# A change to a kernel

A Trainium2 kernel in raw Bass. Each change is traced through the code before it is run; then its result is given, and at the end why.

## The kernel

This version passes the check below. Parts that the changes do not touch are left out, as marked.

~~~python
import math
from contextlib import ExitStack
import concourse.bass as bass
from concourse import mybir
from concourse.alu_op_type import AluOpType as ALU
F32 = mybir.dt.float32
U32 = mybir.dt.uint32
I32 = mybir.dt.int32
ACT = mybir.ActivationFunctionType
AX = mybir.AxisListType.X
P = 128
LN_EPS = 1e-5
TOP_K = 8
NOWHERE = 1 << 15
GONE = -3.0e38
BANKS = 8
RING = 4
ORDER_A = [
    (0, "pre", "ctxT", "dve"), (1, "post", "va1", "dve"), (2, "pre", "k0", "act"), (2, "post", "wo", "dve"),
    (4, "pre", "k1", "act"), (4, "pre", "xT", "dve"), (5, "pre", "q", "act"), (5, "post", "lnT", "dve"),
    (6, "post", "h_in", "act"), (7, "pre", "v2", "dve"), (8, "post", "gate_f", "act"), (9, "own", "r0", "act"),
    (11, "post", "gate_g", "act"), (12, "own", "va0", "dve"), (13, "own", "r1", "act"), (15, "pre", "v01", "dve"),
# ... lines 23 to 29 stand in the diff
    (9, "pre", "k3", "dve"), (9, "own", "r1", "act"), (10, "pre", "k5", "act"), (10, "own", "va1", "dve"),
    (10, "own", "r2", "act"), (12, "pre", "q0", "act"), (12, "pre", "v00", "dve"), (12, "pre", "v01", "act"),
    (13, "post", "rank", "dve"), (13, "own", "r3", "act"), (14, "post", "shared_down", "dve"),
    (14, "pre", "v02", "act"), (15, "pre", "k6", "dve"), (15, "pre", "q1", "act"), (15, "own", "va2", "dve"),
    (15, "pre", "k7", "act"),
]
def wait(eng, sem, value):
    if isinstance(value, int) and value <= 0:
        return
    eng.wait_ge(sem, value)
# ... lines 40 to 59 left out
class Lanes:
    def __init__(self, order, n_seq):
        self.order, self.n_seq = order, n_seq
        self.lane = {name: lane for _, _, name, lane in order}
        self.n = {(lane, k): sum(x[1] == k and x[3] == lane for x in order)
                  for lane in set(self.lane.values()) for k in ("pre", "post", "own")}
    def before(self, i, name):
        lane = self.lane[name]
        pre, post, own = (self.n[lane, k] for k in ("pre", "post", "own"))
# ... lines 69 to 79 left out
        for _, kind, x, of in self.order:
# ... lines 81 to 89 left out
    def run(self, hooks, i, h, par, first=False, last=False):
# ... lines 91 to 99 left out
def walk(eng, n_seq, body):
    body(0, 0, True, False)
    body(1, 1, False, False)
    with eng.Fori(1, n_seq // 2 - 1) as pair:
        body(pair * 2, 0, False, False)
        body(pair * 2 + 1, 1, False, False)
    body(n_seq - 2, 0, False, False)
    body(n_seq - 1, 1, False, True)
# ... lines 108 to 114 left out
    NB, NQ, _ = t["x"].shape
    E = t["L1_ffn_W_up"].shape[0]
# ... lines 117 to 119 left out
def allocate(nc, es, t):
    def sb(name, shape):
        return es.enter_context(nc.sbuf_tensor(name, shape, F32))
    NB, NQ, D = t["x"].shape
    H = 16
    INNER = t["L1_xattn_Wq"].shape[1]
    E = t["L1_ffn_W_up"].shape[0]
    CC = D // P
    w = dict(
        ident=sb("ident", [P, P]),
# ... lines 130 to 145 left out
def allocate_a(nc, es, t):
    def sb(name, shape):
        return es.enter_context(nc.sbuf_tensor(name, shape, F32))
    NB, NQ, D = t["x"].shape
    CC = D // P
# ... lines 151 to 161 left out
def setup(nc, t, w, bank):
    NB, NQ, D = t["x"].shape
    H, CC = 16, D // P
    DK0 = D // H
    E = t["L1_ffn_W_up"].shape[0]
    with ExitStack() as es:
        def sb(name, shape):
            return es.enter_context(nc.sbuf_tensor(name, shape, F32))
        def sem(name):
            return es.enter_context(nc.semaphore(name))
# ... lines 172 to 184 left out
        loads = [
# ... lines 186 to 199 left out
        with nc.Block() as block:
# ... lines 201 to 208 left out
            def _(pool):
                ident = w["ident"]
# ... lines 211 to 230 left out
            def _(pe):
# ... lines 232 to 238 left out
                ident = w["ident"]
# ... lines 240 to 254 left out
            def _(dve):
# ... lines 256 to 274 left out
                nc.vector.tensor_scalar(w["half"][:, 1:2], rows_i[:, 2:3], float(DK0) ** -0.5, None, ALU.mult).then_inc(halved, 1)
                dve.wait_ge(halved, 4)
                nc.vector.tensor_scalar(w["half"][:, 0:1], w["half"][:, 1:2], -1.0, float(DK0) ** -0.5, ALU.mult, ALU.add).then_inc(halved, 1)
                dve.wait_ge(halved, 5)
                for e in range(2):
                    nc.vector.tensor_scalar(w["bq0h"][:, e, :], w["bq0"][:], w["half"][:, e:e + 1], None, ALU.mult).then_inc(scaled, 1)
                dve.wait_ge(state, 1)
                for c in range(CC):
                    nc.vector.tensor_scalar(w["cT"][:, c, :], w["cT"][:, c, :], in_c[:, c:c + 1], None, ALU.add).then_inc(scaled, 1)
# ... lines 284 to 290 stand in the diff
    H, CC = 16, D // P
    DK = D // H
    KEYS = key_chunks(NK)
    KC = len(KEYS)
    NT = H // 4
    NV = 2
    assert D == 2 * P and ctx.shape[2] == P and DK == 16
# ... lines 298 to 300 left out
    ident, g_tanh = w["ident"], w["g_tanh"]
    LEAD = 4
    RING = 8
# ... lines 304 to 307 left out
    def loads(j, par):
        return (j - par) * 8 + 16
# ... lines 310 to 321 left out
    for one, other in (("ctxT", "k0"), ("ctxT", "k1"), ("ctxT", "v01"), ("ctxT", "v2"), ("xT", "q"), ("va1", "wo"), ("wo", "lnT"),
                       ("lnT", "gate_f"), ("lnT", "gate_i"), ("lnT", "gate_g"), ("lnT", "h_in")):
        assert place(one) < place(other)
    last_post = later("gate_f", "gate_i", "gate_g", "h_in")
    with ExitStack() as es:
        def sb(name, shape):
            return es.enter_context(nc.sbuf_tensor(f"{name}_0", shape, F32))
        def sem(name):
            return es.enter_context(nc.semaphore(f"{name}_0"))
        kT = [sb(f"kT{n}", [P, CC, NK]) for n in range(2)]
        qT = [sb(f"qT{n}", [P, CC, 2, NQ]) for n in range(2)]
        ctxn = [sb(f"ctxn{n}", [P, KC, P]) for n in range(2)]
        ctxT = sb("ctxT", [P, NK])
# ... lines 335 to 337 left out
        xln, x1ln = sb("xln", [NQ, D]), sb("x1ln", [NQ, D])
        xT, x1T = sb("xT", [P, CC, NQ]), sb("x1T", [P, CC, NQ])
        stage = sb("stage", [NQ, 2 * D])
        E = t["L1_ffn_W_up"].shape[0]
# ... lines 342 to 346 left out
        prob = sb("prob", [NQ, RING, KC * P])
        pT = sb("pT", [P, PT_RING, KC * NQ])
        oT = [sb(f"oT{n}", [P, NV, NQ]) for n in range(2)]
        stats, spare = sb("stats", [NQ, 2, 16]), sb("spare", [NQ, 2])
        nmax, rsum, rinv = sb("nmax", [NQ, 4]), sb("rsum", [NQ, 2, H]), sb("rinv", [NQ, H])
# ... lines 352 to 358 stand in the diff
        lane_full, lane_free = ({lane: sem(f"{lane}_lane_{a}") for lane in lane_bank} for a in ("full", "free"))
        x_stats, x_rstd, x_normed, xres_ready = sem("x_stats"), sem("x_rstd"), sem("x_normed"), sem("xres_ready")
        y_stats, y_rstd, y_normed = sem("y_stats"), sem("y_rstd"), sem("y_normed")
# ... lines 362 to 366 left out
        def freed(eng, j, name):
            wait(eng, lane_free[uses.lane[name]], uses.out(j, name))
        with nc.Block() as block:
            @block.sync
            def _(sp):
                def load(j, par):
                    wait(sp, x_normed, j - 1)
                    wait(sp, xres_ready, j - 1)
                    sp.dma_start(xt[par][:], seq(x, j)).then_inc(x_in[par], 16)
                    freed(sp, j - 2, "ctxT")
                    whole = NK // P * P
                    rows = ctx[bass.ds(j, 1)].rearrange("o k d -> (o k) d")
                    sp.dma_start(ctxn[par][:, :KC - 1, :], rows[:whole].rearrange("(c p) d -> p c d", p=P)).then_inc(ctx_in[par], 16)
                    sp.dma_start(ctxn[par][:NK - whole, KC - 1, :], rows[whole:]).then_inc(ctx_in[par], 16)
# ... lines 381 to 386 stand in the diff
                layer1_weights = [
                    (w["wk1"][:], t["L1_xattn_Wk"]), (w["wv1"][:], t["L1_xattn_Wv"]), (w["wq1"][:], t["L1_xattn_Wq"].rearrange(chunked, p=P)),
# ... lines 389 to 391 left out
                for dst, src in layer1_weights:
                    sp.dma_start(dst, src).then_inc(weights_in, 16)
                def clear(row):
                    sp.dma_start(rows_d[bass.ds(row, P), :], nowhere[:]).then_inc(cleared, 16)
# ... lines 396 to 411 stand in the diff
                def scores(i, par, g):
                    wait(pe, exped, H * i + 4 * g)
                    if g == 0:
                        freed(pe, i, later("q", "k0"))
                    elif g == 2:
                        freed(pe, i, "k1")
                    for r in range(4):
                        rows = slice(32 * r, 32 * r + 32)
# ... lines 420 to 428 left out
                def lane(name, n):
                    wait(pe, lane_free[uses.lane[name]], n)
                    return lane_bank[uses.lane[name]]
                def left(mm, name):
                    mm.then_inc(lane_full[uses.lane[name]], 1)
# ... lines 434 to 447 left out
                def transposed(name, src, ready):
                    def f(j, par, n):
                        misc = lane(name, n)
                        pe.wait_ge(ready, j + 1)
                        for c in range(CC):
                            mm = pe.transpose(misc[:, c * NQ:(c + 1) * NQ], src[:, c * P:(c + 1) * P], ident[:NQ, :NQ])
                        left(mm, name)
                    return f
# ... lines 456 to 463 left out
                def ctx_transposed(j, par, n):
                    misc = lane("ctxT", n)
                    pe.wait_ge(ctx_in[par], 2 * loads(j, par))
                    for c, (k, size) in enumerate(KEYS):
                        mm = pe.transpose(misc[:, k:k + size], ctxn[par][:size, c, :], ident[:size, :size])
                    left(mm, "ctxT")
# ... lines 470 to 475 left out
                def v(name, cs):
                    def f(j, par, n):
                        misc = lane(name, n)
                        for a, c in enumerate(cs):
                            k, size = KEYS[c]
# ... lines 481 to 490 left out
                def wo(p, par, n):
# ... lines 492 to 526 left out
                def body(i, par, first, last):
                    for g in range(NT):
                        n = 4 * g
                        turn(i, n)
                        turn(i, n + 1)
                        uses.run(hooks, i, n, par, first, last)
                        next_scores(i, par, g, last)
                        uses.run(hooks, i, n + 1, par, first, last)
                        turn(i, n + 2)
                        turn(i, n + 3)
                        uses.run(hooks, i, n + 2, par, first, last)
                        uses.run(hooks, i, n + 3, par, first, last)
# ... lines 539 to 546 left out
            def full(eng, lane, n):
                eng.wait_ge(lane_full[lane], n + 1)
                return lane_bank[lane]
# ... lines 550 to 552 left out
            def _(act):
# ... lines 554 to 608 left out
                def body(i, par, first, last):
                    for g in range(NT):
                        n = 4 * g
                        keep_turned(i, n)
                        uses.run(hooks, i, n, par, first, last)
                        keep_turned(i, n + 1)
                        uses.run(hooks, i, n + 1, par, first, last)
                        next_exponentials(i, par, n, last)
                        keep_turned(i, n + 2)
                        next_exponentials(i, par, n + 1, last)
                        uses.run(hooks, i, n + 2, par, first, last)
                        next_exponentials(i, par, n + 2, last)
                        next_exponentials(i, par, n + 3, last)
                        uses.run(hooks, i, n + 3, par, first, last)
# ... lines 623 to 626 left out
            def _(dve):
# ... lines 628 to 631 left out
                def keep_turned(i, n):
                    dve.wait_ge(turned, H * i + n + 1)
                    room_in_pT(dve, i, n)
                    nc.vector.tensor_copy(pT[:, n % PT_RING, :], pt_bank[n % 2][:, :KC * NQ]).then_inc(kept_dve, 1)
# ... lines 636 to 643 left out
                def normalise(v):
                    def f(i, par, n):
                        misc = full(dve, "dve", n)
                        freed(dve, i, f"r{v}")
                        nc.vector.tensor_tensor(oT[par][:, v, :], misc[:, :NQ], rT[:, v, :], ALU.mult).then_inc(lane_free["dve"], 1)
# ... lines 649 to 658 left out
                def moments_x(j, par):
                    dve.wait_ge(x_in[par], loads(j, par))
# ... lines 661 to 663 left out
                def moments_y(p):
                    freed(dve, p, "wo")
                    moments(stage[:, 0:D], stats[:, 1, :], p, y_stats)
                def norm_y(p):
                    norm(stage[:, 0:D], x1ln, stats[:, 1, :], p, y_rstd, y_normed)
                def keep_xT(j, par, n):
                    misc = full(dve, "dve", n)
# ... lines 671 to 676 stand in the diff
                        misc = full(dve, "dve", n)
                        if isinstance(j, int) and j == 0:
                            dve.wait_ge(padded, 2)
                        wait(dve, lane_full["dve"], uses.out(j - 2, "va1"))
                        for a, c in enumerate(cs):
                            size = KEYS[c][1]
# ... lines 683 to 687 left out
                        ins.then_inc(lane_free["dve"], 1)
                    return f
                def residual(p, par, n):
                    misc = full(dve, "dve", n)
                    dve.wait_ge(xres_ready, p + 1)
                    wait(dve, stored, 16 * p)
                    nc.vector.scalar_tensor_tensor(out=stage[:, 0:D], in0=misc[:NQ, :D], scalar=g_tanh[:NQ, 0:1],
                                                   in1=xres[par][:], op0=ALU.mult, op1=ALU.add).then_inc(lane_free["dve"], 1)
                def keep_lnT(p, par, n):
                    misc = full(dve, "dve", n)
                    nc.vector.tensor_copy(flat(x1T[:]), misc[:, :CC * NQ]).then_inc(lane_free["dve"], 1)
# ... lines 699 to 737 left out
                def body(i, par, first, last):
                    for g in range(NT):
                        n = 4 * g
                        uses.run(hooks, i, n, par, first, last)
                        parts(i, n, par, first, last)
                        next_maximum(i, par, n, last)
                        next_maximum(i, par, n + 1, last)
                        uses.run(hooks, i, n + 1, par, first, last)
                        parts(i, n + 1, par, first, last)
                        keep_turned(i, n + 3)
                        next_maximum(i, par, n + 2, last)
                        next_maximum(i, par, n + 3, last)
                        uses.run(hooks, i, n + 2, par, first, last)
                        parts(i, n + 2, par, first, last)
                        uses.run(hooks, i, n + 3, par, first, last)
                        parts(i, n + 3, par, first, last)
# ... lines 754 to 767 left out
            def _(pool):
# ... lines 769 to 771 left out
                def before(j, par):
                    power(stats[:, 0, :], j, x_stats, x_rstd)
                    pool.wait_ge(x_in[par], loads(j, par))
# ... lines 775 to 778 left out
                nc.gpsimd.memset(prob[:, :, NK:], 0.0).then_inc(padded, 1)
# ... lines 780 to 785 left out
                def body(i, par, first, last):
                    if not last:
                        before(i + 1, 1 - par)
                    if first:
                        pool.wait_ge(nowhere_made, 2)
                        pool.wait_ge(rows_known, 2)
                        for n in range(9):
                            nc.gpsimd.indirect_dma_start(rows_d, bass.IndirectOffsetOnAxis(ap=by_pool[:, n:n + 1], axis=0),
                                                         nowhere[:], None).then_inc(cleared_by_pool, 16)
                    if not first:
                        power(stats[:, 1, :], i - 1, y_stats, y_rstd)
# ... lines 797 to 803 stand in the diff
    H, CC = 16, D // P
    DK = t["L1_xattn_Wq"].shape[1] // H
    PAIRS = H * DK // P
    KEYS = key_chunks(NK)
    KC = len(KEYS)
    E = t["L1_ffn_W_up"].shape[0]
# ... lines 810 to 815 left out
    ident, g_tanh = w["ident"], w["g_tanh"]
    RING = 8
# ... lines 818 to 821 left out
    def loads(j, par):
        return (j - par) * 8 + 16
    def kept_by_dve(n):
        return n % 4 in DVE_KEEPS
    def place(name):
# ... lines 827 to 835 stand in the diff
        each = len(DVE_KEEPS) * NT
        return each * i + mine, (H - each) * i + n - mine
    with ExitStack() as es:
        def sb(name, shape):
            return es.enter_context(nc.sbuf_tensor(f"{name}_1", shape, F32))
        def sem(name):
            return es.enter_context(nc.semaphore(f"{name}_1"))
        in_wup = pieces(wup)
# ... lines 844 to 855 stand in the diff
        xT, x1T = sb("xT", [P, CC, NQ]), sb("x1T", [P, CC, NQ])
        stage, x3 = sb("stage", [NQ, D]), sb("x3", [NQ, D])
        pT = sb("pT", [P, PT_RING, KC * NQ])
        oT = [sb(f"oT{n}", [P, PAIRS, NQ]) for n in range(2)]
# ... lines 860 to 868 left out
        rows = sb("rows", [NQ, TOP_K, D + 2])
        rows_last = flat(pT[:])[:NQ, :TOP_K * (D + 2)].rearrange("q (k d) -> q k d", k=TOP_K)
        ids_last, slot_w_last = in_wq([NQ, TOP_K]).bitcast(U32), in_wq([NQ, TOP_K])
        CAP, N = experts_shape(t)
# ... lines 873 to 882 left out
        x_in, ctx_in = ([sem(f"{a}{n}") for n in range(2)] for a in ("x_in", "ctx_in"))
# ... lines 884 to 887 left out
        lane_full, lane_free = ({lane: sem(f"{lane}_lane_{a}") for lane in lane_bank} for a in ("full", "free"))
        x_stats, x_rstd, x_normed, xres_ready = sem("x_stats"), sem("x_rstd"), sem("x_normed"), sem("xres_ready")
        y_stats, y_rstd, y_normed = sem("y_stats"), sem("y_rstd"), sem("y_normed")
# ... lines 891 to 899 left out
        def freed(eng, j, name):
            wait(eng, lane_free[uses.lane[name]], uses.out(j, name))
        def all_freed(eng, j, *names):
            for of in lane_bank:
                mine = [name for name in names if uses.lane[name] == of]
                if mine:
                    freed(eng, j, later(*mine))
        with nc.Block(no_gpsimd_drain=True) as block:
            @block.sync
            def _(sp):
                def load(j, par):
# ... lines 911 to 921 stand in the diff
                load(0, 0)
                load(1, 1)
                for e in range(0, E, 8):
                    sp.dma_start(wdn[:, e:e + 8, :], t["L1_ffn_W_down"][e:e + 8].rearrange("e p d -> p e d")).then_inc(wdn_in, 16)
                def body(i, par, first, last):
                    if not (isinstance(i, int) and i + 2 >= NB):
                        load(i + 2, par)
                    if not first and not last:
                        store(i - 1)
                walk(nc.sync, NB, body)
                def experts_up(group):
                    e = 16 * group
                    for c in range(CC):
                        sp.dma_start(wup[:, e:e + 16, c * P:(c + 1) * P],
                                     t["L1_ffn_W_up"][e:e + 16, c * P:(c + 1) * P, :].rearrange("e p f -> p e f")).then_inc(wup_in, 16)
# ... lines 937 to 943 left out
                sp.wait_ge(lane_full["dve"], uses.out(NB - 1, "va3"))
                experts_up(3)
                sp.wait_ge(made, N_TABLE)
                sp.dma_start(table_d.rearrange("(c p) k -> p c k", p=P), tab).then_inc(tab_out, 16)
                sp.wait_ge(tab_out, 16)
                sp.dma_start(table, table_d.rearrange("(o n) k -> o (n k)", o=1)).then_inc(tab_in, 16)
# ... lines 950 to 955 left out
            def _(pe):
# ... lines 957 to 971 left out
                def lane(name, n):
                    wait(pe, lane_free[uses.lane[name]], n)
                    return lane_bank[uses.lane[name]]
                def other_lane(name, j, before):
                    if uses.lane[before] != uses.lane[name]:
                        freed(pe, j, before)
                def left(mm, name):
                    mm.then_inc(lane_full[uses.lane[name]], 1)
                def values(g):
                    def f(i, par, n):
# ... lines 982 to 990 left out
                        left(mm, f"va{g}")
                    return f
                def transposed(name, src, ready):
                    def f(j, par, n):
                        misc = lane(name, n)
                        pe.wait_ge(ready, j + 1)
                        for c in range(CC):
# ... lines 998 to 1009 stand in the diff
                        other_lane(f"q{g}", j, "xT")
                        for a in range(4):
                            p = 4 * g + a
                            for c in range(CC):
                                mm = pe.matmul(misc[:, a * NQ:(a + 1) * NQ], w["wq1"][:, c, p * P:(p + 1) * P], xT[:, c, :],
                                               start=(c == 0), stop=(c == CC - 1))
                        left(mm, f"q{g}")
                    return f
# ... lines 1018 to 1031 stand in the diff
                        left(mm, f"v{half}{c}")
                    return f
                def inverse(g):
# ... lines 1035 to 1041 left out
                def wo(p, par, n):
# ... lines 1043 to 1046 left out
                def router(p, par, n):
# ... lines 1048 to 1051 left out
                def rank(p, par, n):
# ... lines 1053 to 1058 left out
                def shared_up(p, par, n):
                    misc = lane("shared_up", n)
                    other_lane("shared_up", p, "lnT")
                    for c in range(CC):
                        mm = pe.matmul(misc[:, :NQ], w["sup"][:, c, :], x1T[:, c, :], start=(c == 0), stop=(c == CC - 1))
                    left(mm, "shared_up")
                def shared_down(p, par, n):
                    misc = lane("shared_down", n)
# ... lines 1067 to 1073 stand in the diff
                hooks |= {f"va{g}": values(g) for g in range(NT)}
                uses.run(hooks, -1, None, 1, first=True)
                pe.wait_ge(prob_padded, 1)
# ... lines 1077 to 1082 left out
                def body(i, par, first, last):
                    for g in range(NT):
                        n = 4 * g
                        uses.run(hooks, i, n, par, first, last)
                        next_scores(i, par, g, last)
                        uses.run(hooks, i, n + 1, par, first, last)
                        turn(i, n)
                        turn(i, n + 1)
                        uses.run(hooks, i, n + 2, par, first, last)
                        turn(i, n + 2)
                        turn(i, n + 3)
                        uses.run(hooks, i, n + 3, par, first, last)
                for i in range(NB):
                    body(i, i % 2, i == 0, i == NB - 1)
                def count():
                    pe.wait_ge(exped, H * NB)
                    pe.matmul(bank[0][:, :E], w["ones"][:NQ, :], w["chosen"][:], start=True, stop=False)
                    pe.matmul(bank[0][:, :E], w["ones"][:NQ, :], rt[:, 4, :], start=False, stop=True).then_inc(counted, 1)
# ... lines 1101 to 1113 left out
            def full(eng, lane, n):
                eng.wait_ge(lane_full[lane], n + 1)
                return lane_bank[lane]
# ... lines 1117 to 1124 left out
            def _(act):
# ... lines 1126 to 1190 left out
                def body(i, par, first, last):
                    for g in range(NT):
                        n = 4 * g
                        tanhs(i, n, last)
                        uses.run(hooks, i, n, par, first, last)
                        next_exponentials(i, par, n, last)
                        tanhs(i, n + 1, last)
                        uses.run(hooks, i, n + 1, par, first, last)
                        keep_turned(i, n)
                        keep_turned(i, n + 1)
                        next_exponentials(i, par, n + 1, last)
                        tanhs(i, n + 2, last)
                        uses.run(hooks, i, n + 2, par, first, last)
                        next_exponentials(i, par, n + 2, last)
                        next_exponentials(i, par, n + 3, last)
                        tanhs(i, n + 3, last)
                        uses.run(hooks, i, n + 3, par, first, last)
                        keep_turned(i, n + 2)
                        keep_turned(i, n + 3)
# ... lines 1210 to 1213 left out
            def _(dve):
# ... lines 1215 to 1230 left out
                def normalise(g):
                    def f(i, par, n):
                        misc = full(dve, "dve", n)
                        freed(dve, i, f"r{g}")
                        nc.vector.tensor_tensor(flat(oT[par][:, 2 * g:2 * g + 2, :]), misc[:, :2 * NQ], rT[:, g % 2, :],
                                                ALU.mult).then_inc(lane_free["dve"], 1)
# ... lines 1237 to 1246 left out
                def h_sum(j, par):
                    dve.wait_ge(x_in[par], loads(j, par))
# ... lines 1249 to 1257 left out
                def norm_x(j, par):
                    norm(xt[par][:, 0:D], xln, stats[:, 0, :], j, x_rstd, x_normed)
                def moments_y(p):
                    freed(dve, p, "wo")
                    moments(stage[:], stats[:, 1, :], p, y_stats)
                def norm_y(p):
                    wait(dve, kept_rows, p)
                    norm(stage[:], x1ln, stats[:, 1, :], p, y_rstd, y_normed)
# ... lines 1266 to 1274 stand in the diff
                        wait(dve, scored, H * (j - 1))
                        nc.vector.tensor_copy(kT[par][:, p, :], misc[:, :NK]).then_inc(lane_free["dve"], 1)
                    return f
                def keep_v(half, c):
                    def f(j, par, n):
                        misc = full(dve, "dve", n)
                        room_in_vals(dve, j, half)
                        nc.vector.tensor_copy(vals[:KEYS[c][1], c, half * HALF:(half + 1) * HALF], misc[:KEYS[c][1], :HALF]).then_inc(lane_free["dve"], 1)
                    return f
                def residual(p, par, n):
                    misc = full(dve, "dve", n)
                    dve.wait_ge(xres_ready, p + 1)
                    nc.vector.scalar_tensor_tensor(out=stage[:], in0=misc[:NQ, :D], scalar=g_tanh[:NQ, 1:2],
                                                   in1=xres[par][:], op0=ALU.mult, op1=ALU.add).then_inc(lane_free["dve"], 1)
                def keep_lnT(p, par, n):
                    misc = full(dve, "dve", n)
                    nc.vector.tensor_copy(flat(x1T[:]), misc[:, :CC * NQ]).then_inc(lane_free["dve"], 1)
# ... lines 1292 to 1301 left out
                def keep_affinity(p, par, n):
                    misc = full(dve, "dve", n)
                    nc.vector.tensor_copy(rt[:, 0, :], misc[:NQ, :E]).then_inc(lane_free["dve"], 1)
                    dve.wait_ge(lane_free["dve"], n + 1)
# ... lines 1306 to 1326 left out
                def place_in(p, par, n):
                    misc = full(dve, "dve", n)
                    nc.vector.tensor_tensor(placing[:, 0, :], misc[:NQ, :E], w["region"][:NQ, :], ALU.add).then_inc(lane_free["dve"], 1)
                    dve.wait_ge(lane_free["dve"], n + 1)
# ... lines 1331 to 1352 left out
                    nc.vector.tensor_tensor(hs[:], hs[:], z[:], ALU.mult).then_inc(shared, 1)
                def keep_x3(p, par, n):
                    misc = full(dve, "dve", n)
# ... lines 1356 to 1362 stand in the diff
                hooks |= {f"va{g}": normalise(g) for g in range(NT)}
                parts_x = [(0, h_sum), (1, moments_x), (1, norm_x)]
# ... lines 1365 to 1374 left out
                nc.vector.memset(prob[:, :, NK:], 0.0).then_inc(prob_padded, 1)
# ... lines 1376 to 1391 left out
                def body(i, par, first, last):
                    for g in range(NT):
                        n = 4 * g
                        inverses(i, par, n)
                        uses.run(hooks, i, n, par, first, last)
                        parts(i, n, par, first, last)
                        next_maximum(i, par, n, last)
                        next_maximum(i, par, n + 1, last)
                        next_maximum(i, par, n + 2, last)
                        inverses(i, par, n + 1)
                        uses.run(hooks, i, n + 1, par, first, last)
                        parts(i, n + 1, par, first, last)
                        next_maximum(i, par, n + 3, last)
                        inverses(i, par, n + 2)
                        uses.run(hooks, i, n + 2, par, first, last)
                        parts(i, n + 2, par, first, last)
                        inverses(i, par, n + 3)
                        uses.run(hooks, i, n + 3, par, first, last)
                        parts(i, n + 3, par, first, last)
# ... lines 1411 to 1413 left out
                def post(name):
# ... lines 1415 to 1469 left out
            def _(pool):
# ... lines 1471 to 1508 left out
                def body(i, par, first, last):
                    if not last:
                        before(i + 1, 1 - par)
                    if not first:
                        after(i - 1)
# ... lines 1514 to 1535 left out
def expert_phase(nc, t, w, bank, rows_d, results_d, x3_d, out, table, beyond, hid, wup, wdn):
    NB, NQ, D = t["x"].shape
    E = t["L1_ffn_W_up"].shape[0]
    CAP, N = experts_shape(t)
# ... lines 1540 to 1543 left out
    CC = D // P
    with ExitStack() as es:
        def sem(name):
            return es.enter_context(nc.semaphore(name))
        def sb(name, shape):
            return es.enter_context(nc.sbuf_tensor(name, shape, F32))
# ... lines 1550 to 1557 left out
        ident = w["ident"]
        OWN = NB * NQ // P
        RUN, GAP = 4 * D, 8
        GROUP = RUN // D
        assert OWN * P == NB * NQ and OWN % GROUP == 0 and TOP_K * D == 2 * RUN
        in_wup, in_wdn = pieces(wup), pieces(wdn)
        EACH = E * D // (2 * (RUN + GAP))
        got = [of([P, 2, RUN + GAP]) for of in (in_wup, in_wdn) for _ in range(EACH)]
        GOT = len(got)
# ... lines 1567 to 1591 left out
        with nc.Block() as block:
# ... lines 1593 to 1673 left out
            def _(dve):
                def keep_xT(n, b):
# ... lines 1676 to 1683 left out
                def body(n, b):
                    if inside(n + 2):
                        keep_xT(n + 2, b)
                    keep_hT(n, b)
                tiles(body)(nc.vector)
                dve.wait_ge(x3_here, 16 * (OWN // GROUP))
                for n in range(OWN):
                    one = got[n % GOT]
# ... lines 1692 to 1694 left out
                    nc.vector.tensor_tensor(one[:, 0, :2 * D], one[:, 0, :2 * D], one[:, 0, 2 * D:RUN], ALU.add).then_inc(summed, 1)
                    dve.wait_ge(summed, 3 * n + 2)
                    nc.vector.tensor_tensor(one[:, 0, :D], one[:, 0, :D], one[:, 0, D:2 * D], ALU.add).then_inc(summed, 1)
                    to = x3[:, n // GROUP, n % GROUP * D:(n % GROUP + 1) * D]
                    dve.wait_ge(summed, 3 * n + 3)
                    nc.vector.tensor_tensor(to, to, one[:, 0, :D], ALU.add).then_inc(added, 1)
            @block.scalar
            def _(act):
                def silu(n, b):
                    act.wait_ge(upped, n + 1)
                    nc.scalar.activation(hid[:, b % 2, :], bank[2 + b % 2][:, :P], ACT.Silu).then_inc(silued, 1)
                def keep_result(n, b):
                    wait(act, res_out[b % RES], passes(n, b, RES))
                    act.wait_ge(downed, n + 1)
                    nc.scalar.activation(res[:, b % RES, :], bank[6 + b % 2][:, :D], ACT.Copy, scale=xr[:, b % RB, D + 1:D + 2]).then_inc(res_made, 1)
                silu(0, 0)
                def body(n, b):
                    if inside(n - 2):
                        keep_result(n - 2, (b - 2) % RB)
                    if inside(n + 1):
                        silu(n + 1, (b + 1) % RB)
# ... lines 1716 to 1718 left out
                half = GROUP // 2
                for g in range(OWN // GROUP):
# ... lines 1721 to 1723 left out
                    else:
                        for a in range(2):
                            act.wait_ge(added, g * GROUP + (a + 1) * half)
                            act.dma_start(out_rows[:, g, a * half * D:(a + 1) * half * D],
                                          x3[:, g, a * half * D:(a + 1) * half * D]).then_inc(written, 16)
                act.wait_ge(written, 16 * (OWN // GROUP + 1))
def build_kernel(nc, t, out):
    NB, NQ, D = t["x"].shape
# ... lines 1732 to 1737 stand in the diff
    table_d = nc.dram_tensor("tile_table", [-(-N // P) * P, 2], I32).ap()
    with ExitStack() as es:
        def sb(name, shape, dt=F32):
            return es.enter_context(nc.sbuf_tensor(name, shape, dt))
        bank = [es.enter_context(nc.psum_tensor(f"bank{n}", [P, 512], F32)) for n in range(BANKS)]
        w = allocate(nc, es, t)
# ... lines 1744 to 1757 stand in the diff
        'L0_ffn_bi', 'L0_ffn_wc', 'L0_ffn_uc', 'L0_ffn_bc', 'L0_ffn_wo', 'L0_ffn_uo', 'L0_ffn_bo', 'L0_ffn_in_c',
        'L1_xattn_Wq', 'L1_xattn_Wk', 'L1_xattn_Wv', 'L1_xattn_Wo', 'L1_xattn_bo', 'L1_ffn_centroids',
# ... lines 1760 to 1775 left out
~~~

## The check

Each version is built for the chip and then run in the instruction-level simulator with its race detector on. The run must end, and the outputs must be finite and agree with the reference within bounds. A version can fail by a data race, a semaphore race, a deadlock, NaN or inf, wrong values, a read of memory that it has not written, or a refusal by the build. The simulator fills memory that was never written with NaN and refuses most reads of bytes that still belong to an earlier tile. The race detector takes semaphore waits and drains, with what follows from them, as order. Queue order serves between TensorE's matmuls and transposes, except in the row-tile case below; on another engine it does not order a compute instruction's write after an earlier compute instruction's read, whatever the distance. It also counts as data races, when nothing orders them, two engines on one PSUM bank and 32-partition quadrant, reads included; two matmuls from different row tiles of one tiling mode into one bank and quadrant; and two Pool instructions in which different Q7 cores both read or both write the same 16 partitions, the cores being counted from each operand's start partition. A wait on an engine's compute instruction covers its earlier compute instructions. Most reads of SBUF or PSUM bytes last written under another tensor's name are refused, padding included.

## Change 1, to the kernel above

~~~diff
--- before.py
+++ after.py
@@ -23,7 +23,7 @@
     (15, "post", "gate_i", "act"),
 ]
 ORDER_C = [
-    (0, "pre", "ctxT", "dve"), (1, "post", "va3", "dve"), (1, "own", "v10", "act"), (1, "own", "v11", "dve"),
+    (1, "post", "va3", "dve"), (1, "own", "v10", "act"), (1, "own", "v11", "dve"),
     (2, "own", "r0", "act"), (2, "post", "wo", "dve"), (3, "own", "v12", "act"), (3, "pre", "k2", "dve"),
     (5, "pre", "k4", "act"), (5, "post", "lnT", "dve"), (6, "pre", "k1", "act"), (6, "pre", "xT", "dve"),
     (7, "own", "va0", "dve"), (8, "pre", "k0", "act"), (8, "post", "router", "dve"), (9, "post", "shared_up", "act"),
@@ -284,7 +284,7 @@
                 dve.wait_ge(more, 5)
                 nc.vector.tensor_scalar(w["region"][:], region_i[:], 8.0, 1.0, ALU.mult, ALU.add).then_inc(scaled, 1)
                 dve.wait_ge(scaled, 6 + CC)
-def layer0_phase(nc, t, w, bank, x1pre_d, rows_d):
+def layer0_phase(nc, t, w, bank, x1pre_d, ctxT_d, rows_d):
     x, ctx = t["x"], t["ctx_512"]
     NB, NQ, D = x.shape
     NK = ctx.shape[1]
@@ -352,7 +352,7 @@
         rexp, rT = sb("rexp", [NQ, NV, P]), sb("rT", [P, NV, NQ])
         gates, upd = sb("gates", [P, 3, CC, NQ]), sb("upd", [P, 3, CC * NQ])
         x_in, ctx_in = ([sem(f"{a}{n}") for n in range(2)] for a in ("x_in", "ctx_in"))
-        stored, weights_in = sem("stored"), sem("weights_in")
+        stored, weights_in, ctxT_out = sem("stored"), sem("weights_in"), sem("ctxT_out")
         scored, maxed, exped = sem("scored"), sem("maxed"), sem("exped")
         turned, kept_dve, kept_act = sem("turned"), sem("kept_dve"), sem("kept_act")
         inverted, expanded = sem("inverted"), sem("expanded")
@@ -381,6 +381,9 @@
                 def store(p):
                     freed(sp, p, "h_in")
                     sp.dma_start(seq(x1pre_d, p), stage[:]).then_inc(stored, 16)
+                def pass_on(j):
+                    freed(sp, j, "ctxT")
+                    sp.dma_start(ctxT_d[bass.ds(j, 1)].rearrange("o p k -> (o p) k"), ctxT[:]).then_inc(ctxT_out, 16)
                 load(0, 0)
                 load(1, 1)
                 chunked = "(c p) n -> p c n"
@@ -396,16 +399,20 @@
                 def body(i, par, first, last):
                     if not (isinstance(i, int) and i + 2 >= NB):
                         load(i + 2, par)
+                    if not last:
+                        pass_on(i + 1)
                     if not first:
                         store(i - 1)
                     if not isinstance(i, int):
                         clear(i * (2 * CAP))
                         clear(i * (2 * CAP) + CAP)
                 sp.wait_ge(nowhere_made, 2)
+                pass_on(0)
                 walk(nc.sync, NB, body)
                 store(NB - 1)
                 sp.wait_ge(cleared, 16 * (E - 8))
                 sp.wait_ge(stored, 16 * NB)
+                sp.wait_ge(ctxT_out, 16 * NB)
                 sp.wait_ge(weights_in, 16 * len(layer1_weights))
             @block.tensor
             def _(pe):
@@ -671,6 +678,7 @@
                     nc.vector.tensor_copy(flat(xT[:]), misc[:, :CC * NQ]).then_inc(lane_free["dve"], 1)
                 def keep_ctxT(j, par, n):
                     misc = full(dve, "dve", n)
+                    wait(dve, ctxT_out, 16 * j)
                     nc.vector.tensor_copy(ctxT[:], misc[:, :NK]).then_inc(lane_free["dve"], 1)
                 def keep_v(cs):
                     def f(j, par, n):
@@ -797,7 +805,7 @@
                 walk(nc.gpsimd, NB, body)
                 power(stats[:, 1, :], NB - 1, y_stats, y_rstd)
                 pool.wait_ge(cleared_by_pool, 16 * 9)
-def layer1_phase(nc, t, w, bank, x1pre_d, rows_d, x3_d, wdn, wup, table_d, table, beyond, in_wq):
+def layer1_phase(nc, t, w, bank, x1pre_d, ctxT_d, rows_d, x3_d, wdn, wup, table_d, table, beyond, in_wq):
     x, ctx = t["x"], t["ctx_512"]
     NB, NQ, D = x.shape
     NK = ctx.shape[1]
@@ -827,9 +835,8 @@
         return [x for _, _, x, _ in uses.order].index(name)
     def later(*names):
         return max(names, key=place)
-    for one, other in ([("ctxT", f"k{p}") for p in range(PAIRS)] + [("ctxT", f"v0{c}") for c in range(KC)]
-                       + [("xT", "q0"), ("xT", "q1"), ("va3", "wo"), ("wo", "lnT"), ("lnT", "router"), ("lnT", "shared_up"),
-                          ("router", "rank"), ("shared_up", "shared_down"), ("va0", "va1"), ("va1", "va2"), ("r0", "r1"), ("r1", "r2")]):
+    for one, other in ([("xT", "q0"), ("xT", "q1"), ("va3", "wo"), ("wo", "lnT"), ("lnT", "router"), ("lnT", "shared_up"),
+                        ("router", "rank"), ("shared_up", "shared_down"), ("va0", "va1"), ("va1", "va2"), ("r0", "r1"), ("r1", "r2")]):
         assert place(one) < place(other)
     def kept(i, n):
         mine = sum(kept_by_dve(m) for m in range(n))
@@ -844,12 +851,12 @@
         kT0, qT0, ctxT0 = in_wup([P, PAIRS, NK]), in_wup([P, PAIRS, NQ]), in_wup([P, NK])
         assert PAIRS * (NK + NQ) < E // 4 * D < PAIRS * (NK + NQ) + NK
         kT1, qT1 = in_wup([P, PAIRS, NK]), in_wup([P, PAIRS, NQ])
-        ctxT1, ctxn0, ctxn1 = in_wup([P, NK]), in_wup([P, KC, P]), in_wup([P, KC, P])
+        ctxT1 = in_wup([P, NK])
         h_in, h_out, xln = in_wup([NQ, D]), in_wup([NQ, D]), in_wup([NQ, D])
-        kT, qT, ctxT, ctxn = (kT0, kT1), (qT0, qT1), (ctxT0, ctxT1), (ctxn0, ctxn1)
+        kT, qT, ctxT = (kT0, kT1), (qT0, qT1), (ctxT0, ctxT1)
         prob = in_wup([NQ, RING, KC * P])
         vals = in_wup([P, KC, H * DK])
-        assert 2 * PAIRS * (NK + NQ) + 2 * NK + 2 * KC * P + 3 * D + RING * KC * P > E // 4 * 3 * D
+        assert 2 * PAIRS * (NK + NQ) + 2 * NK + 3 * D + RING * KC * P > E // 4 * 3 * D
         xt = [sb(f"xt{n}", [NQ, 2 * D]) for n in range(2)]
         xres = [sb(f"xres{n}", [NQ, D]) for n in range(2)]
         x1ln = sb("x1ln", [NQ, D])
@@ -911,11 +918,8 @@
                     wait(sp, x_normed, j - 1)
                     wait(sp, xres_ready, j - 1)
                     sp.dma_start(xt[par][:], seq(x1pre_d, j)).then_inc(x_in[par], 16)
-                    freed(sp, j - 2, "ctxT")
-                    whole = NK // P * P
-                    rows = ctx[bass.ds(j, 1)].rearrange("o k d -> (o k) d")
-                    sp.dma_start(ctxn[par][:, :KC - 1, :], rows[:whole].rearrange("(c p) d -> p c d", p=P)).then_inc(ctx_in[par], 16)
-                    sp.dma_start(ctxn[par][:NK - whole, KC - 1, :], rows[whole:]).then_inc(ctx_in[par], 16)
+                    all_freed(sp, j - 2, *(f"k{p}" for p in range(PAIRS)), *(f"v{half}{c}" for half in range(2) for c in range(KC)))
+                    sp.dma_start(ctxT[par][:], ctxT_d[bass.ds(j, 1)].rearrange("o p k -> (o p) k")).then_inc(ctx_in[par], 16)
                 def store(p):
                     freed(sp, p, "shared_down")
                     sp.dma_start(seq(x3_d, p), x3[:]).then_inc(x3_out, 16)
@@ -998,12 +1002,6 @@
                             mm = pe.transpose(misc[:, c * NQ:(c + 1) * NQ], src[:, c * P:(c + 1) * P], ident[:NQ, :NQ])
                         left(mm, name)
                     return f
-                def ctx_transposed(j, par, n):
-                    misc = lane("ctxT", n)
-                    pe.wait_ge(ctx_in[par], 2 * loads(j, par))
-                    for c, (k, size) in enumerate(KEYS):
-                        mm = pe.transpose(misc[:, k:k + size], ctxn[par][:size, c, :], ident[:size, :size])
-                    left(mm, "ctxT")
                 def q(g):
                     def f(j, par, n):
                         misc = lane(f"q{g}", n)
@@ -1018,14 +1016,14 @@
                 def k(p):
                     def f(j, par, n):
                         misc = lane(f"k{p}", n)
-                        other_lane(f"k{p}", j, "ctxT")
+                        pe.wait_ge(ctx_in[par], loads(j, par))
                         mm = pe.matmul(misc[:, :NK], w["wk1"][:, p * P:(p + 1) * P], ctxT[par][:], start=True, stop=True)
                         left(mm, f"k{p}")
                     return f
                 def v(half, c):
                     def f(j, par, n):
                         misc = lane(f"v{half}{c}", n)
-                        other_lane(f"v{half}{c}", j, "ctxT")
+                        pe.wait_ge(ctx_in[par], loads(j, par))
                         k, size = KEYS[c]
                         mm = pe.matmul(misc[:size, :HALF], ctxT[par][:, k:k + size],
                                        w["wv1"][:, half * HALF:(half + 1) * HALF], start=True, stop=True)
@@ -1067,7 +1065,7 @@
                     pe.wait_ge(shared, 3 * (p + 1))
                     mm = pe.matmul(misc[:NQ, :D], hs[:], w["sdn"][:], start=True, stop=True)
                     left(mm, "shared_down")
-                hooks = {"xT": transposed("xT", xln, x_normed), "ctxT": ctx_transposed, "wo": wo, "lnT": transposed("lnT", x1ln, y_normed),
+                hooks = {"xT": transposed("xT", xln, x_normed), "wo": wo, "lnT": transposed("lnT", x1ln, y_normed),
                          "router": router, "rank": rank, "shared_up": shared_up, "shared_down": shared_down}
                 hooks |= {f"q{g}": q(g) for g in range(2)} | {f"k{p}": k(p) for p in range(PAIRS)}
                 hooks |= {f"v{half}{c}": v(half, c) for half in range(2) for c in range(KC)} | {f"r{g}": inverse(g) for g in range(NT)}
@@ -1266,9 +1264,6 @@
                 def keep_xT(j, par, n):
                     misc = full(dve, "dve", n)
                     nc.vector.tensor_copy(flat(xT[:]), misc[:, :CC * NQ]).then_inc(lane_free["dve"], 1)
-                def keep_ctxT(j, par, n):
-                    misc = full(dve, "dve", n)
-                    nc.vector.tensor_copy(ctxT[par][:], misc[:, :NK]).then_inc(lane_free["dve"], 1)
                 def keep_k(p):
                     def f(j, par, n):
                         misc = full(dve, "dve", n)
@@ -1356,7 +1351,7 @@
                     wait(dve, x3_out, 16 * p)
                     nc.vector.scalar_tensor_tensor(out=x3[:], in0=misc[:NQ, :D], scalar=g_tanh[:NQ, 3:4],
                                                    in1=stage[:], op0=ALU.mult, op1=ALU.add).then_inc(lane_free["dve"], 1)
-                hooks = {"xT": keep_xT, "ctxT": keep_ctxT, "wo": residual, "lnT": keep_lnT,
+                hooks = {"xT": keep_xT, "wo": residual, "lnT": keep_lnT,
                          "router": keep_affinity, "rank": place_in, "shared_down": keep_x3}
                 hooks |= {f"k{p}": keep_k(p) for p in range(PAIRS) if uses.lane[f"k{p}"] == "dve"}
                 hooks |= {f"v{half}{c}": keep_v(half, c) for half in range(2) for c in range(KC) if uses.lane[f"v{half}{c}"] == "dve"}
@@ -1732,6 +1727,7 @@
     E = t["L1_ffn_W_up"].shape[0]
     CAP, N = experts_shape(t)
     x1pre_d = nc.dram_tensor("x1_and_h_in", [NB, NQ, 2 * D], F32).ap()
+    ctxT_d = nc.dram_tensor("context_turned", [NB, t["ctx_512"].shape[2], t["ctx_512"].shape[1]], F32).ap()
     x3_d = nc.dram_tensor("x3", [NB, NQ, D], F32).ap()
     rows_d = nc.dram_tensor("expert_rows", [E * CAP + P, D + 2], F32).ap()
     results_d = nc.dram_tensor("expert_results", [NB * NQ * TOP_K, D], F32).ap()
@@ -1744,14 +1740,14 @@
         with ExitStack() as layer0:
             w |= allocate_a(nc, layer0, t)
             setup(nc, t, w, bank)
-            layer0_phase(nc, t, w, bank, x1pre_d, rows_d)
+            layer0_phase(nc, t, w, bank, x1pre_d, ctxT_d, rows_d)
         with ExitStack() as weights:
             wdn = weights.enter_context(nc.sbuf_tensor("wdn", [P, E, D], F32))
             wup = weights.enter_context(nc.sbuf_tensor("wup", [P, E, D], F32))
             in_wq = pieces(w["wq1"])
             table = in_wq([1, table_d.shape[0] * 2]).bitcast(I32)
             beyond, hid = in_wq([P, table_d.shape[0]]), in_wq([P, 2, P])
-            layer1_phase(nc, t, w, bank, x1pre_d, rows_d, x3_d, wdn, wup, table_d, table, beyond, in_wq)
+            layer1_phase(nc, t, w, bank, x1pre_d, ctxT_d, rows_d, x3_d, wdn, wup, table_d, table, beyond, in_wq)
             expert_phase(nc, t, w, bank, rows_d, results_d, x3_d, out, table, beyond, hid, wup, wdn)
 _INS = ['x', 'ctx_512', 'g_xattn', 'g_ffn', 'L0_xattn_Wq', 'L0_xattn_bq', 'L0_xattn_Wk', 'L0_xattn_bk', 'L0_xattn_Wv',
         'L0_xattn_bv', 'L0_xattn_Wo', 'L0_xattn_bo', 'L0_ffn_wf', 'L0_ffn_uf', 'L0_ffn_bf', 'L0_ffn_wi', 'L0_ffn_ui',
~~~

### Trace

1. The hunks in order.
- ORDER_C loses `(0, "pre", "ctxT", "dve")`, so every dve lane count in layer 1 drops by one per sequence.
- `layer0_phase` gains `ctxT_d` and a semaphore `ctxT_out`.
- Layer 0 sync gains `pass_on(j)`: a DMA from the single SBUF `ctxT` to `ctxT_d[j]`. It is called for 0 before `walk`, for i+1 in each body, and an end wait of 16*NB is added.
- Layer 0 `keep_ctxT` gains `wait(dve, ctxT_out, 16 * j)`.
- Layer 1 place assertions lose the ctxT pairs; `ctxn0` and `ctxn1` go, and the size assertion loses `2 * KC * P`.
- Layer 1 `load` drops two context DMAs for one that writes `ctxT[par]`, with `all_freed(sp, j - 2, k..., v...)` in front.
- Layer 1 PE drops `ctx_transposed`; `k` and `v` wait on `ctx_in[par]`. DVE drops `keep_ctxT`. Both hook tables drop the name.
- `build_kernel` adds DRAM `context_turned` [NB, 128, NK].

2. Layer 0 `ctxT`: can DVE overwrite it under the outgoing DMA? keep_ctxT(1) waits for 16, which only pass_on(0) supplies. keep_ctxT(2) waits for 32. A middle keep_ctxT(j) waits for 16*j, the sum of j finished DMAs. pass_on(j) itself waits `freed(sp, j, "ctxT")`, so the copy has been written. Do two DMAs share the semaphore in flight? pass_on(j+1) follows keep_ctxT(j+1), which has already seen 16*(j+1), so pass_on(j) has landed whole. The partial-count hazard that the Trainium skill's DMA page describes is therefore absent.

3. Does layer 0 sync hang? Trip i=0: load(2) waits for counts reached in the prologue. pass_on(1) waits for ctxT of sequence 1, made at head 0 of iteration 0 from load(1), issued before the walk. Trip i=5: load(7), then pass_on(6), whose context came by load(6) in trip 4, then store(4), whose h_in falls at head 6 of iteration 5. DVE at head 0 of iteration 6 wants 16*7, and pass_on(6) was the seventh. In the last trip `last` skips pass_on, and pass_on(NB-1) ran in trip NB-2. The total is NB DMAs, which matches `sp.wait_ge(ctxT_out, 16 * NB)`. No cycle appears.

4. `ctxT_d`: who writes it before the layer 1 reads? NB DMAs of [128, NK] fill every row, and the end wait precedes the end of the block. The shapes agree, since the assertion has `ctx.shape[2] == P`. SBUF to DRAM issued from sync is a plain transfer. Both layers use `key_chunks(NK)`, and the transposed context is the same matrix, so the values hold.

5. The `ctx_in` count in layer 1: `loads(j, par) = (j - par) * 8 + 16`. For j=0 it gives 16, for j=2 32, for j=3 with par 1 32. One DMA per load gives 16 per trip of that parity, so the count is right. The old factor of 2 left with the second DMA.

6. The size assertion: with PAIRS=8, D=256, E=64, KC=3 and RING=8 it asks 16(NK+NQ) + 2NK + 768 + 3072 > 12288, that is 8(NK+NQ) + NK > 4224. The untouched assertion gives only 8(NK+NQ) + NK > 4096. NK and NQ are not printed, so a build refusal stays open but cannot be shown.

7. Layer 1 `ctxT[par]` is now written by load(j) while earlier readers may remain. Which readers exist? `k(p)` and `v(half, c)` both read `ctxT[par]` on PE. Their kinds in ORDER_C: k0 to k7, v00, v01 and v02 are "pre", executed for sequence j during iteration j-1. But `(1, "own", "v10", "act")`, `(1, "own", "v11", "dve")` and `(3, "own", "v12", "act")` are "own", executed for sequence j during iteration j itself.

8. What does `all_freed` wait for? It groups names by lane and calls `freed(eng, j, later(*mine))`; `later` is `max(names, key=place)`, and `place` is the index in the order list alone. The kind plays no part.
- On act, the candidates are k0, k1, k4, k5, k7, v01, v02, v10 and v12. The greatest index is k7, at head 15, kind "pre".
- On dve, they are k2, k3, k6, v00 and v11. The greatest index is k6, also head 15 and "pre".
So the waits cover k7(j-2) and k6(j-2), which complete in iteration j-3. v10, v11 and v12 of j-2 run in iteration j-2, after both.

9. Run by hand: sync body(0) issues load(2, 0). `x_normed >= 1` and `xres_ready >= 1` concern sequence 0, whose norm feeds the prologue's "pre" xT. The lane waits ask for k7(0) and k6(0), which the prologue `uses.run(hooks, -1, None, 1, first=True)` makes. Then the DMA writes `ctxT[0]`. PE reads `ctxT[0]` for v10(0) and v11(0) at head 1 of iteration 0 and v12(0) at head 3. Does anything order those reads before the DMA?

10. In a middle trip i=6, sync has done store(4) in trip 5, needing shared_down(4), a "post" at head 14 of iteration 5. load(8, 0) then waits for k7(6), head 15 of iteration 5. v12(6) is at head 3 of iteration 6, still reading `ctxT[0]`. The xres part of pool's `before` is left out, but it concerns sequence i prepared during iteration i-1 (`before(i + 1, 1 - par)`), so it gives no printed order after v12(i). The reads' own wait, `pe.wait_ge(ctx_in[par], loads(j, par))`, asks only for the older load and passes whether or not the newer one is running. Nothing closes this: a DMA write and PE reads of the same SBUF bytes are unordered. The old form was safe, because `ctxT[par]` was rewritten by DVE keep_ctxT(i+2) after a PE transpose in iteration i+1.

11. Remaining places. The last trips load nothing beyond NB-1, so there is no out-of-bounds access. For j = 0 and 1 `all_freed` gets negative sequences. The body of `before` is left out; by plain counting, a negative sequence gives no positive value, and `wait` skips values up to 0. The k and v matmul operands are unchanged. The dropped `other_lane` waits are replaced by `ctx_in`, which covers the data. The xT wait of `q` is untouched.

12. Weighing: the unordered write of `ctxT[par]` by load(i+2) against v10, v11 and v12 of sequence i is present from the first trip and on every trip that loads. Wrong values could follow on unlucky timing, but the detector should meet the race first. A refusal by the size assertion would come earlier, but rests on unprinted sizes. The forecast is a data race.

Verdict before the run: it fails with a data race (chance of passing: 5 in 100).

### Result

The version failed with a data race.

~~~text
RaceCondition: Single-core race (core 0)
READ(wup) without proper synchronization with prior op WRITE(wup) that updates ctx_in0_1 to 32, but this READ only waited on ctx_in0_1 >= 16. The prior op is SDMA packets on HWDGE queue of SP (qSPDynamicHW) engines 0,1,2,3,4,5,6,7,8,9,10,11,12,13,14,15 (#260 on engine 0).
Prior Instruction I-15602 :  SP DMACopy wait:S[act_lane_free_1]>=9 out=[dt.float32@wup_set+3896:[[16384, 128], [1, 375]]] in=[dt.float32@context_turned_set+96000:[[375, 128], [1, 375]]] queue=qSPDynamicHW mode=Copy oob_is_err=True cce_op=AluOpType.bypass single_packet=False ant_dge_precooked=True  update:S[ctx_in0_1]+=16
Current Instruction I-15788 :  PE Matmult wait:S[ctx_in0_1]>=16 out=[dt.float32@bank7_set:[[512, 128], [1, 512]]] in=[dt.float32@wv1_set+512:[[1024, 128], [1, 512]], dt.float32@wup_set+3896:[[16384, 128], [1, 128]]] start_tensor_calc=True stop_tensor_calc=True tile_size=(128, 128) tile_position=(0, 0)  update:S[act_lane_full_1]++1
~~~

## Trying a fix

Steps 7 to 9 found this: I-15602 is `load(2, 0)` writing `ctxT[0]`, its `act_lane_free_1` wait of 9 being k7(0). I-15788 is v10(0), waiting only for 16 on `ctx_in0_1`. The repair must wait for the "own" readers instead, which follow every "pre" reader on PE.

~~~diff
--- before.py
+++ after.py
@@ -919,5 +919,5 @@
                     wait(sp, xres_ready, j - 1)
                     sp.dma_start(xt[par][:], seq(x1pre_d, j)).then_inc(x_in[par], 16)
-                    all_freed(sp, j - 2, *(f"k{p}" for p in range(PAIRS)), *(f"v{half}{c}" for half in range(2) for c in range(KC)))
+                    all_freed(sp, j - 2, *(f"v1{c}" for c in range(KC)))
                     sp.dma_start(ctxT[par][:], ctxT_d[bass.ds(j, 1)].rearrange("o p k -> (o p) k")).then_inc(ctx_in[par], 16)
                 def store(p):
~~~

The waits become v12(j-2) on act and v11(j-2) on dve. They cover v10 and all earlier PE reads of that buffer. They fall by head 3 of iteration j-2, while `load(j)` is first needed in iteration j-1, so no cycle appears. What remains is the unprinted count for sequences -2 and -1, expected to be at most 0, and any race hidden behind this one in the reused `wup` space. A pass is likely. Chance of passing: 87 in 100.

The patched version passed the check.

The run confirms that waiting for v12 on act and v11 on dve removes the race, that no second fault was behind it, and that the count for negative sequences, left open, does no harm. The patched version was not run on a chip. It cures the fault and keeps the whole change. It gives up only the overlap of `load(j)` with those reads. "must wait for the "own" readers instead" is too strong: waiting for them as well would do.

## Why change 1 failed

The Trainium skill's overview calls unsynced concurrent access a real hazard, so a chip could read sequence 2's context for sequence 0; not run.

In the earlier passing kernel, DVE wrote `ctxT[par]` only after a PE transpose queued behind v12.

The trace in hindsight. The forecast was right, and by the real cause. Steps 8 and 9 decided it and hold.

Step 6's open doubt is settled. Offset 3896 equals 8 * (375 + NQ), giving NQ = 112. Then 16 * 487 + 750 + 768 + 3072 = 12382 exceeds 12288, and 8 * 487 + 375 = 4271 exceeds 4224. The assertion holds.

Step 10 leaned partly on the left-out part of pool's `before`; the message settles that nothing there orders v10(0) against `load(2, 0)`. Step 11 leaned on the left-out body of `Lanes.before` for negative sequences; the failed run got past `load(0, 0)` and `load(1, 1)` to `load(2, 0)`, and the patched version passed, so those counts did not block either version.

To carry over. When a DMA takes over a buffer that an engine used to rewrite, list every reader, including those that run an iteration later than the rest. A "latest reader" chosen by place in a schedule list alone is sure to be the latest only among entries of the same iteration offset.
